# A change to a kernel

A Trainium2 kernel in raw Bass for eight cores. Each change is traced through the code before it is run; then its result is given, and at the end why.

## The inputs

From the reference program:

~~~python
kernel_name = 'mk_recurrent_d1_jaxref_1024_0d6967'
def setup_inputs(seed: int = 0):
    np.random.seed(seed)
    _w = jnp.asarray
    def _L0_attn_setup():
        import jax, jax.numpy as jnp
        import numpy as np
        import math
        D_MODEL = 1024
        N_HEADS = 16
        D_HEAD = D_MODEL // N_HEADS
        DECAY_MAX = 0.99
        LN_EPS = 1e-05
        def _decay_mask(S):
            i = jnp.arange(S, dtype=jnp.float32)[:, None]
            j = jnp.arange(S, dtype=jnp.float32)[None, :]
            diff = i - j
            return jnp.where(diff >= 0, jnp.power(jnp.float32(DECAY_MAX), diff), 0.0)
        key = jax.random.key(seed)
        ks = jax.random.split(key, 12)
        B, S = (2, 2048)
        x = jax.random.normal(ks[0], (B, S, D_MODEL), dtype=jnp.float32)
        def w(k):
            return jax.random.normal(k, (D_MODEL, D_MODEL), dtype=jnp.float32) * 0.02
        return {'x': x, 'Wq': w(ks[1]), 'bq': jnp.zeros((D_MODEL,), jnp.float32), 'Wk': w(ks[2]), 'bk': jnp.zeros((D_MODEL,), jnp.float32), 'Wv': w(ks[3]), 'bv': jnp.zeros((D_MODEL,), jnp.float32), 'Wg': w(ks[4]), 'bg': jnp.zeros((D_MODEL,), jnp.float32), 'Wo': w(ks[5]), 'bo': jnp.zeros((D_MODEL,), jnp.float32), 'gamma': jnp.ones((D_MODEL,), jnp.float32), 'beta': jnp.zeros((D_MODEL,), jnp.float32)}
    _L0_attn_in = _L0_attn_setup()
    def _L0_ffn_setup():
        import jax, jax.numpy as jnp
        import numpy as np
        N_EMBD = 1024
        N_STATE = 4096
        key = jax.random.key(seed)
        k_x, k_w1, k_b1, k_w2, k_b2 = jax.random.split(key, 5)
        x = jax.random.normal(k_x, (4, 2048, N_EMBD), dtype=jnp.float32)
        w1 = jax.random.normal(k_w1, (N_EMBD, N_STATE), dtype=jnp.float32) * (1.0 / np.sqrt(N_EMBD))
        b1 = jax.random.normal(k_b1, (N_STATE,), dtype=jnp.float32) * 0.02
        w2 = jax.random.normal(k_w2, (N_STATE, N_EMBD), dtype=jnp.float32) * (1.0 / np.sqrt(N_STATE))
        b2 = jax.random.normal(k_b2, (N_EMBD,), dtype=jnp.float32) * 0.02
        return {'x': x, 'w1': w1, 'b1': b1, 'w2': w2, 'b2': b2}
    _L0_ffn_in = _L0_ffn_setup()
    _d = {
        "L0_attn_x": _L0_attn_in["x"],
        "L0_attn_Wq": _L0_attn_in["Wq"],
        "L0_attn_bq": _L0_attn_in["bq"],
        "L0_attn_Wk": _L0_attn_in["Wk"],
        "L0_attn_bk": _L0_attn_in["bk"],
        "L0_attn_Wv": _L0_attn_in["Wv"],
        "L0_attn_bv": _L0_attn_in["bv"],
        "L0_attn_Wg": _L0_attn_in["Wg"],
        "L0_attn_bg": _L0_attn_in["bg"],
        "L0_attn_Wo": _L0_attn_in["Wo"],
        "L0_attn_bo": _L0_attn_in["bo"],
        "L0_attn_gamma": _L0_attn_in["gamma"],
        "L0_attn_beta": _L0_attn_in["beta"],
        "L0_ffn_w1": _L0_ffn_in["w1"],
        "L0_ffn_b1": _L0_ffn_in["b1"],
        "L0_ffn_w2": _L0_ffn_in["w2"],
        "L0_ffn_b2": _L0_ffn_in["b2"],
    }
    _x0 = _d["L0_attn_x"]
    _d["L0_attn_x"] = jax.random.normal(jax.random.fold_in(jax.random.key(seed), 1), (2, 8192, 1024), dtype=_x0.dtype)
    del _x0
    return _d
~~~

## The kernel

This version passes the check below. Parts that the changes do not touch are left out, as marked.

~~~python
import numpy as np
import ml_dtypes
from contextlib import ExitStack
import concourse.bass as bass
import concourse.mybir as mybir
from concourse.bass_utils import run_bass_kernel_spmd
F32 = mybir.dt.float32
BF16 = mybir.dt.bfloat16
I32 = mybir.dt.int32
AF = mybir.ActivationFunctionType
ALU = mybir.AluOpType
D = 0.99
SEG = 2048
PRE = 3072
CH = 128
NC = SEG // CH
NPT = PRE // 128
NPP = NPT // 2
DM = 1024
NDM = DM // 128
NH, DH = 16, 64
NP = NH // 2
DFF = 4096
NDH = DFF // 128
EPS = 1e-5
MAGIC = 0x5f3759df
D128 = float(D ** 128)
NGF = 4
C_SQ, C_SUM, C_KD, C_EPS, C_BQ, C_BK, C_B1, C_TRI, C_ID = 0, 26, 27, 28, 29, 37, 45, 77, 205
NCC = C_ID + 64
def build_nc():
    nc = bass.Bass("TRN2", target_bir_lowering=False, dynamic_dma_scratch_size=8192)
    xseg = nc.dram_tensor("xseg", [128, NC * DM], F32, kind="ExternalInput")
    xpre = nc.dram_tensor("xpre", [128, NPT * DM], F32, kind="ExternalInput")
    cst = nc.dram_tensor("cst", [128, NCC], F32, kind="ExternalInput")
    Wq = nc.dram_tensor("Wq", [128, NDM * DM], F32, kind="ExternalInput")
    Wk = nc.dram_tensor("Wk", [128, NDM * DM], F32, kind="ExternalInput")
    Wv = nc.dram_tensor("Wv", [128, NDM * DM], F32, kind="ExternalInput")
    Wg = nc.dram_tensor("Wg", [128, NDM * DM], F32, kind="ExternalInput")
    Wo = nc.dram_tensor("Wo", [128, NDM * DM], F32, kind="ExternalInput")
    w1 = nc.dram_tensor("w1", [128, NDH * DM], F32, kind="ExternalInput")
    w2 = nc.dram_tensor("w2", [128, NDH * DM], F32, kind="ExternalInput")
    bkv = nc.dram_tensor("bkv", [128, 2 * DM], F32, kind="ExternalInput")
    bgb = nc.dram_tensor("bgb", [128, 3 * DM], F32, kind="ExternalInput")
    bob = nc.dram_tensor("bob", [128, DM], F32, kind="ExternalInput")
    b2b = nc.dram_tensor("b2b", [128, DM], F32, kind="ExternalInput")
    out = nc.dram_tensor("out", [SEG, DM], F32, kind="ExternalOutput")
    s_scr = nc.dram_tensor("s_scr", [SEG, DM], F32, kind="Internal")
    w1b = nc.dram_tensor("w1b", [128, 24 * DM], BF16, kind="Internal")
    w2b = nc.dram_tensor("w2b", [128, NDH * DM], BF16, kind="Internal")
    st = ExitStack()
    def SB(name, shape, dtype):
        return st.enter_context(nc.sbuf_tensor(name, shape, dtype))
    def PS(name, n):
        return st.enter_context(nc.psum_tensor(name, [128, n], F32))
    def SEM(name):
        return st.enter_context(nc.semaphore(name))
    W3 = SB("W3", [128, 24576], BF16)
    WGO = SB("WGO", [128, 16384], BF16)
    W1A = SB("W1A", [128, 8192], BF16)
    xnT = SB("xnT", [128, 16384], BF16)
    AB = SB("AB", [128, 16384], BF16)
    HB = SB("HB", [128, 16384], BF16)
    EB = SB("EB", [128, 5120], F32)
    cS = SB("cS", [128, NCC], F32)
# ... lines 66 to 75 left out
    ident = cS[:, C_ID:C_ID + 64].bitcast(BF16)
    tri4 = cS[:, C_TRI:C_TRI + 128].unsqueeze(1).broadcast_to([128, 4, 128])
    def Wv_(dm, c0, n): return W3[:, 1024 * dm + c0:1024 * dm + c0 + n]
    def Wk_(dm, c0, n): return W3[:, 8192 + 1024 * dm + c0:8192 + 1024 * dm + c0 + n]
    def Wq_(dm, c0, n): return W3[:, 16384 + 1024 * dm + c0:16384 + 1024 * dm + c0 + n]
    def Wg_(dm, c0, n): return WGO[:, 1024 * dm + c0:1024 * dm + c0 + n]
    def Wo_(dm, c0, n): return WGO[:, 8192 + 1024 * dm + c0:8192 + 1024 * dm + c0 + n]
    def XH(j, c0, n):
        if j < 8:
            return W3[:, 16384 + 1024 * j + c0:16384 + 1024 * j + c0 + n]
        return WGO[:, 1024 * (j - 8) + c0:1024 * (j - 8) + c0 + n]
    def MS(at, c0, n): return W1A[:, 1024 * at + c0:1024 * at + c0 + n]
    def w1_(k, dm):
        if k < 8:
            return W1A[:, 1024 * k + 128 * dm:1024 * k + 128 * dm + 128]
        return W3[:, 1024 * (k - 8) + 128 * dm:1024 * (k - 8) + 128 * dm + 128]
    def w2_(lt, c0):
        if lt < 16:
            return WGO[:, 1024 * lt + c0:1024 * lt + c0 + 512]
        return AB[:, 1024 * (lt - 16) + c0:1024 * (lt - 16) + c0 + 512]
    def xnT_(dm, t0, n):
        return xnT[:, 2048 * dm + t0:2048 * dm + t0 + n]
    xnT3 = xnT[:, :].rearrange("p (d n) -> p d n", n=2048)
    MS3 = W1A[:, :].rearrange("p (b n) -> p b n", n=1024)
    Qb = [AB[:, 0:1024], AB[:, 1024:2048]]
    Kt = [AB[:, 2048:3072], AB[:, 3072:4096]]
    Kpad = AB[:, 4096:6144]
    Kp4 = Kpad.rearrange("p (h two n) -> p h two n", two=2, n=128)
    Vb = [AB[:, 6144:7168], AB[:, 7168:8192]]
    Pb = [AB[:, 8192:8704], AB[:, 8704:9216]]
    xnb = AB[:, 9216:10240]
    Gb = AB[:, 10240:12288].bitcast(F32)
    GG = AB[:, 14336:16384].bitcast(F32)
# ... lines 109 to 115 left out
    sstg = [EB[:, 1024:2048], AB[:, 12288:14336].bitcast(F32)]
    As = EB[:, 2048:2560].bitcast(BF16)
    AsT = EB[:, 2560:3072].bitcast(BF16)
    S = EB[:, 3072:3584]
    S3 = S.rearrange("p (h n) -> p h n", n=64)
    Sbd = EB[:, 3584:4096].bitcast(BF16)
    Sbd3 = Sbd.rearrange("p (h n) -> p h n", n=128)
    boS = EB[:, 4096:5120]
    xpb = ([HB[:, 4096:8192].bitcast(F32), HB[:, 0:4096].bitcast(F32)]
           + [AB[:, 4096 * k:4096 * k + 4096].bitcast(F32) for k in range(4)]
           + [EB[:, 0:2048], EB[:, 2048:4096]]
           + [xnT[:, 4096 * k:4096 * k + 4096].bitcast(F32) for k in range(4)])
    TP = [AB[:, 10240 + 1024 * k:11264 + 1024 * k] for k in range(6)] + [
# ... lines 129 to 136 left out
    ring = [PS("ring%d" % k, 512) for k in range(4)]
    psc = PS("psc", 1024)
    pR = PS("pR", 1024)
    ringb = [k[:, :].bitcast(BF16) for k in ring]
    bank = [ring[0][:, :], ring[1][:, :], ring[2][:, :], ring[3][:, :],
            psc[:, 0:512], psc[:, 512:1024], pR[:, 0:512], pR[:, 512:1024]]
    (U_K0, U_K1, U_G0, U_G1, U_V0, U_V1, U_Q0, U_AT, U_Q1, U_XT, U_KT, U_O0, U_O1) = range(13)
    def slot(i, u):
        return (13 * i + u) % 4
    def hslot(k):
        return (13 * NC + (k + 4 if k < 2 else k + 5 if k < 3 else k + 7 if k < 6
                           else k + 8 if k < 7 else k + 10)) % 4
    l_cst, l_bkv, l_bg, l_bo = SEM("consts_in"), SEM("bkv_in"), SEM("bgb_in"), SEM("bo_in")
    l_b2 = SEM("b2_in")
    l_xp = [SEM("xpre%d_in" % k) for k in range(NPP)]
    l_x0 = SEM("xpre_first_in")
    l_xs = [SEM("xseg0_in"), SEM("xseg1_in")]
    l_wv, l_wk, l_wq, l_wg, l_wo = (SEM("wv_in"), SEM("wk_in"), SEM("wq_in"), SEM("wg_in"),
                                    SEM("wo_in"))
    l_w1a, l_w1c, l_w2c = SEM("w1a_in"), SEM("w1_cast"), SEM("w2_cast")
    l_w1r, l_w2g, l_w2o, l_w2h = SEM("w1r_in"), SEM("w2g_in"), SEM("w2o_in"), SEM("w2h_in")
    l_ss = [SEM("s0_stored"), SEM("s1_stored")]
# ... lines 159 to 167 left out
    p_o = SEM("o_summed")
    p_sc, p_pv = SEM("scores_summed"), SEM("retained_summed")
    p_su = SEM("su_summed")
    p_kt, p_xt, p_at = SEM("k_transposed"), SEM("xn_transposed"), SEM("as_transposed")
# ... lines 172 to 178 left out
    d_zs, d_tp = SEM("z_ready"), SEM("tp_evicted")
    d_bk = SEM("bkd_ready")
    d_k, d_v, d_g = SEM("k_ready"), SEM("v_ready"), SEM("g_evicted")
    d_m = SEM("masked")
    d_su = SEM("state_ready")
    d_t, d_as = SEM("centred"), SEM("as_ready")
# ... lines 185 to 187 left out
    a_xn, a_xt, a_at = SEM("xn_ready"), SEM("xnT_ready"), SEM("asT_ready")
    a_q, a_kt, a_sb, a_sig, a_o = (SEM("q_ready"), SEM("kpad_ready"), SEM("sbd_ready"),
                                   SEM("sigmoid_ready"), SEM("o_evicted"))
    a_h, a_th = SEM("gelu_ready"), SEM("tanh_ready")
    g_ms, g_mb = SEM("zeroed"), SEM("mb_ready")
    g_gg, g_gb, g_s = SEM("gg_ready"), SEM("gb_ready"), SEM("s_ready")
    def sp_prog(e):
        def xpre_pair(pr):
            e.dma_start(out=xpb[pr], in_=xpre[:, 2048 * pr:2048 * pr + 2048]
                        ).then_inc(l_xp[pr], 16)
# ... lines 198 to 202 left out
        def x_chunk(c):
            e.dma_start(out=xg[c % 2], in_=xseg[:, 1024 * c:1024 * c + 1024]
                        ).then_inc(l_xs[c % 2], 16)
        e.wait_ge(a_xh, 2)
        x_chunk(0)
        x_chunk(1)
        e.wait_ge(a_xn, 1)
        x_chunk(2)
        for i in range(NC + 2):
            if i + 3 < NC:
                e.wait_ge(a_xn, i + 2)
                x_chunk(i + 3)
            if i == NC:
                e.wait_ge(p_q, 2 * NC)
                e.wait_ge(l_w1c, 16 * 6)
                e.dma_start(out=W3[:, :], in_=w1b[:, :]).then_inc(l_w1r, 16)
                e.wait_ge(p_g, 2 * NC)
                e.wait_ge(l_w2c, 16 * 8)
                e.dma_start(out=WGO[:, 0:8192], in_=w2b[:, 0:8192]).then_inc(l_w2g, 16)
            if i >= 2:
                o = i - 2
                e.wait_ge(g_s, o + 1)
                e.dma_start(out=s_scr[128 * o:128 * o + 128, :], in_=sstg[o % 2]).then_inc(l_ss[o % 2], 16)
        e.wait_ge(d_as, NC)
        e.wait_ge(p_pv, 4 * NC)
        e.wait_ge(l_ss[1], 8 * NC)
        e.dma_start(out=AB[:, :], in_=w2b[:, 16384:32768]).then_inc(l_w2h, 16)
        e.wait_ge(p_o, 2 * NC)
        e.dma_start(out=WGO[:, 8192:16384], in_=w2b[:, 8192:16384]).then_inc(l_w2o, 16)
        e.wait_ge(a_sb, 2 * NC)
        e.dma_start(out=b2S, in_=b2b[:, :]).then_inc(l_b2, 16)
        e.wait_ge(l_ss[0], 8 * NC)
        def again(q):
            n, c0 = q // 2, 512 * (q % 2)
            e.dma_start(out=xF[q % 2], in_=xseg[:, 1024 * n + c0:1024 * n + c0 + 512]
                        ).then_inc(l_x[q % 2], 16)
            e.dma_start(out=sF[q % 2], in_=s_scr[128 * n:128 * n + 128, c0:c0 + 512]
                        ).then_inc(l_s[q % 2], 16)
# ... lines 241 to 251 left out
    def pool_prog(e):
# ... lines 253 to 257 left out
        e.tensor_copy(mB.rearrange("p (d n) -> p d n", n=128),
                      mcol[:, :].unsqueeze(2).broadcast_to([128, NDM, 128])).then_inc(g_mb, 1)
        e.wait_ge(g_mb, 1)
        e.memset(Sbd, 0.0).then_inc(g_ms, 1)
        e.wait_ge(g_ms, 1)
        e.memset(Kp4[0:64, :, 1, :], 0.0).then_inc(g_ms, 1)
        e.wait_ge(g_ms, 2)
        e.memset(Kp4[64:128, :, 0, :], 0.0).then_inc(g_ms, 1)
        e.wait_ge(p_m, 7)
        e.dma_start(out=W3[:, 16384:24576], in_=Wq[:, :]).then_inc(l_wq, 16)
        e.dma_start(out=WGO[:, 0:8192], in_=Wg[:, :]).then_inc(l_wg, 16)
        e.dma_start(out=HB[:, 10240:16384].bitcast(F32), in_=bgb[:, :]).then_inc(l_bg, 16)
        e.dma_start(out=WGO[:, 8192:16384], in_=Wo[:, :]).then_inc(l_wo, 16)
        e.dma_start(out=boS, in_=bob[:, :]).then_inc(l_bo, 16)
        e.wait_ge(p_tp, 8)
        e.dma_start(out=W1A[:, :], in_=w1[:, 0:8192]).then_inc(l_w1a, 16)
        e.wait_ge(l_bg, 16)
        e.wait_ge(g_ms, 3)
        for i in range(1, NC + 2):
            a, o = i - 1, i - 2
            if a < NC:
# ... lines 279 to 284 left out
                e.tensor_tensor(GG, Gb, gmS, ALU.mult).then_inc(g_gg, 1)
                e.wait_ge(g_gg, a + 1)
                e.tensor_tensor(Gb, Gb, btS, ALU.mult).then_inc(g_gb, 1)
            if 1 <= i <= 6:
                k = i - 1
                e.dma_start(out=w1b[:, 4096 * k:4096 * k + 4096],
                            in_=w1[:, 8192 + 4096 * k:12288 + 4096 * k]).then_inc(l_w1c, 16)
            elif i <= 14:
                k = i - 7
                e.dma_start(out=w2b[:, 4096 * k:4096 * k + 4096],
                            in_=w2[:, 4096 * k:4096 * k + 4096]).then_inc(l_w2c, 16)
            if o >= 0:
# ... lines 297 to 301 left out
    BN = [1, 1, 2, 4, 4, 4, 4, 2, 2]
    B0 = [sum(BN[:b]) for b in range(len(BN))]
    def dve_prog(v):
        nch = [0]
        def step(ins):
            nch[0] += 1
            ins.then_inc(d_ch, 1)
        def after_step():
            v.wait_ge(d_ch, nch[0])
        def bn(src, k):
            step(v.bn_stats(bnst[:, 12 * k:12 * k + 6], src[:, 0:512]))
            step(v.bn_stats(bnst[:, 12 * k + 6:12 * k + 12], src[:, 512:1024]))
            after_step()
            step(v.bn_aggr(mv[:, 2 * k:2 * k + 2], bnst[:, 12 * k:12 * k + 12]))
        def var_of(k, n):
            return mv[:, 2 * k:2 * (k + n)].rearrange("p (t two) -> p t two", two=2)[:, :, 1:2]
        def mean_of(k, n):
            return mv[:, 2 * k:2 * (k + n)].rearrange("p (t two) -> p t two", two=2)[:, :, 0:1]
# ... lines 320 to 424 left out
        for ns in range(2):
# ... lines 426 to 445 left out
        for hh in range(2):
# ... lines 447 to 451 left out
        def K(c):
            for ns in range(2):
                v.wait_ge(p_k, 2 * c + ns + 1)
                if c == 0:
                    v.wait_ge(d_bk, 1)
                if c >= 2:
                    v.wait_ge(p_su, 2 * (c - 1))
                v.scalar_tensor_tensor(Kt[c % 2][:, 512 * ns:512 * ns + 512],
                                       ring[slot(c, U_K0 + ns)][:, :], cS[:, C_KD:C_KD + 1],
                                       bkd[:, 512 * ns:512 * ns + 512], ALU.mult, ALU.add
                                       ).then_inc(d_k, 1)
        def V(c, ns):
            v.wait_ge(p_v, 2 * c + ns + 1)
            if c >= 2:
                v.wait_ge(p_su, 2 * (c - 1))
            v.tensor_tensor(Vb[c % 2][:, 512 * ns:512 * ns + 512], ring[slot(c, U_V0 + ns)][:, :],
                            bvB[:, 512 * ns:512 * ns + 512], ALU.add).then_inc(d_v, 1)
        def G(c, ns):
            if ns == 0 and c >= 1:
                v.wait_ge(d_as, c)
            v.wait_ge(p_g, 2 * c + ns + 1)
            if c == 0:
                v.wait_ge(l_bg, 16)
            v.tensor_tensor(Gb[:, 512 * ns:512 * ns + 512], ring[slot(c + 1, U_G0 + ns)][:, :],
                            bgS[:, 512 * ns:512 * ns + 512], ALU.add).then_inc(d_g, 1)
        def mask(a, b):
            v.wait_ge(p_sc, 4 * a + b + 1)
            if 4 * a + b >= 2:
                v.wait_ge(p_pv, 4 * a + b - 1)
            v.tensor_tensor(Pb[b % 2].rearrange("p (h n) -> p h n", n=128),
                            psc[:, 512 * (b % 2):512 * (b % 2) + 512].rearrange(
                                "p (h n) -> p h n", n=128),
                            tri4, ALU.mult).then_inc(d_m, 1)
        def r_stats(a, ns):
            v.wait_ge(p_pv, 4 * a + 2 * ns + 2)
            step(v.bn_stats(bnst[:, 108 + 6 * ns:114 + 6 * ns], pR[:, 512 * ns:512 * ns + 512]))
        def x_stats(c):
            v.wait_ge(l_xs[c % 2], 16 * (c // 2 + 1))
            bn(xg[c % 2], 8)
            after_step()
            step(v.tensor_scalar(vE[:, 8:9], mv[:, 17:18], EPS, None, ALU.add))
        def x_scale(c):
            cs = slice(NPT + c, NPT + c + 1)
            step(v.tensor_copy(scA[:, cs], nY[:, 8:9]))
            v.scalar_tensor_tensor(biA[:, cs], mv[:, 16:17], -1.0, nY[:, 8:9],
                                   ALU.mult, ALU.mult).then_inc(d_ln, 1)
        def r_scale(k):
            after_step()
            step(v.bn_aggr(mv[:, 18:20], bnst[:, 108:120]))
            after_step()
            step(v.tensor_tensor(vE[:, 9:10], mv[:, 19:20], cS[:, C_EPS:C_EPS + 1], ALU.add))
            rsqrt(slice(k, 10))
        def state(a):
            for hh in range(2):
                r0 = 64 * hh
                v.wait_ge(p_su, 2 * a + 2)
                v.wait_ge(a_sb, 2 * a + 2)
                v.scalar_tensor_tensor(S3[r0:r0 + 64], S3[r0:r0 + 64], D128,
                                       psc3[r0:r0 + 64, :, r0:r0 + 64], ALU.mult, ALU.add
                                       ).then_inc(d_su, 1)
        def late(a):
            v.wait_ge(g_gg, a + 1)
            v.scalar_tensor_tensor(tS, pR[:, :], mv[:, 18:19], GG, ALU.subtract, ALU.mult
                                   ).then_inc(d_t, 1)
            v.wait_ge(d_t, a + 1)
            v.wait_ge(g_gb, a + 1)
            if a >= 1:
                v.wait_ge(p_at, a)
            v.scalar_tensor_tensor(As, tS, nY[:, 9:10], Gb, ALU.mult, ALU.add
                                   ).then_inc(d_as, 1)
        K(0)
        v.wait_ge(p_s0, 1)
        after_step()
        for hh in range(2):
# ... lines 526 to 575 left out
    def act_prog(a):
        def xnorm(c):
            a.wait_ge(d_ln, c + 1)
            if c >= 1:
                a.wait_ge(p_xt, c)
            a.activation(xnb, xg[c % 2], AF.Identity, bias=biA[:, NPT + c:NPT + c + 1],
                         scale=scA[:, NPT + c:NPT + c + 1]).then_inc(a_xn, 1)
        def xT(c):
            a.wait_ge(p_xt, c + 1)
            a.copy(xnT3[:, :, 128 * c:128 * c + 128],
                   ringb[slot(c - 1, U_XT)].rearrange("p (d n) -> p d n", n=128)
                   ).then_inc(a_xt, 1)
        def Q(c, half):
            a.wait_ge(p_q, 2 * c + half + 1)
            if c >= 2:
                a.wait_ge(p_pv, 4 * (c - 1))
            for f in range(4 * half, 4 * half + 4):
                k = a.activation(Qb[c % 2][:, 128 * f:128 * f + 128],
                                 ring[slot(c, [U_Q0, U_Q1][half])]
                                 [:, 128 * (f % 4):128 * (f % 4) + 128],
                                 AF.Identity, bias=cS[:, C_BQ + f:C_BQ + f + 1])
            k.then_inc(a_q, 1)
        def KT(c):
            a.wait_ge(p_kt, c + 1)
            if c == 0:
                a.wait_ge(g_ms, 3)
            else:
                a.wait_ge(p_sc, 4 * c)
            src = ringb[slot(c, U_KT)].rearrange("p (h n) -> p h n", n=128)
            a.copy(Kp4[0:64, :, 0, :], src[0:64]).then_inc(a_kt, 1)
            a.copy(Kp4[64:128, :, 1, :], src[64:128]).then_inc(a_kt, 1)
        def sbd(c):
            a.wait_ge(d_su, 2 * c + 2)
            if c == 0:
                a.wait_ge(g_ms, 1)
            else:
                a.wait_ge(p_pv, 4 * c)
            for hh in range(2):
                r0 = 64 * hh
                a.activation(Sbd3[r0:r0 + 64, :, r0:r0 + 64], S3[r0:r0 + 64], AF.Copy,
                             scale=D128).then_inc(a_sb, 1)
        def sig(c):
            for ns in range(2):
                a.wait_ge(d_g, 2 * c + ns + 1)
                g = Gb[:, 512 * ns:512 * ns + 512]
                a.activation(g, g, AF.Sigmoid).then_inc(a_sig, 1)
        def asT(o, k):
            a.wait_ge(p_at, o + 1)
            if o >= 1:
                a.wait_ge(p_o, 2 * o)
            a.copy(AsT, ringb[k]).then_inc(a_at, 1)
        def O(o, ns, k):
            a.wait_ge(p_o, 2 * o + ns + 1)
            if o >= 2 and ns == 0:
                a.wait_ge(l_ss[o % 2], 16 * (o // 2))
            a.copy(sstg[o % 2][:, 512 * ns:512 * ns + 512], ring[k][:, :]).then_inc(a_o, 1)
        def gelu(g, lt):
            k = 32 * g + lt
            a.wait_ge(p_h, k + 1)
            if lt == 0 and g >= 1:
                a.wait_ge(p_y, 8 * g)
            if k == 8:
                a.wait_ge(d_g, 2 * NC)
                a.wait_ge(g_gb, NC)
            a.activation(HB[:, 512 * lt:512 * lt + 512], ring[hslot(k)][:, :], AF.Gelu,
                         bias=cS[:, C_B1 + lt:C_B1 + lt + 1]).then_inc(a_h, 1)
# ... lines 642 to 676 left out
               bank[3].bitcast(BF16)[:, 384:640].rearrange("p (b n) -> p b n", n=128))
        a.copy(MS(7, 768, 128), bank[3].bitcast(BF16)[:, 640:768]).then_inc(a_pe, 1)
        xnorm(0)
        xT(0)
        xnorm(1)
        Q(0, 0)
        Q(0, 1)
        xT(1)
        KT(0)
        sbd(0)
        for i in range(1, NC):
            o = i - 2
            if i + 1 < NC:
                xnorm(i + 1)
            sig(i - 1)
            Q(i, 0)
            if o >= 0:
                asT(o, slot(i, U_AT))
            Q(i, 1)
            if i + 1 < NC:
                xT(i + 1)
            KT(i)
            if o >= 0:
                O(o, 0, slot(i, U_O0))
                O(o, 1, slot(i, U_O1))
# ... lines 702 to 728 left out
    def pe_prog(t):
        def mm(o, l, r, start, stop):
            return t.matmul(o, l, r, start=start, stop=stop, skip_group_check=True)
# ... lines 732 to 752 left out
        def turn(at, bk, k0):
            for k, bt in enumerate(range(at + 1, NDM)):
                i = t.transpose(bank[bk].bitcast(BF16)[:, 128 * (k0 + k):128 * (k0 + k) + 128],
                                MS(at, 128 * bt, 128), ident)
            i.then_inc(p_tr, 1)
# ... lines 758 to 778 left out
        for ns in range(2):
            for at in range(NDM):
                i = mm(bank[ns], mB[:, 128 * at:128 * at + 128], Wv_(at, 512 * ns, 512),
                       at == 0, at == NDM - 1)
            i.then_inc(p_z, 1)
        def xT(c):
            t.wait_ge(a_xn, c + 1)
            if c == 0:
                t.wait_ge(d_zs, 2)
            else:
                t.wait_ge(d_v, 2 * c)
            k = ringb[slot(c - 1, U_XT)]
            for dm in range(NDM):
                i = t.transpose(k[:, 128 * dm:128 * dm + 128], xnb[:, 128 * dm:128 * dm + 128],
                                ident)
            i.then_inc(p_xt, 1)
        for n in range(NDM):
            at = 7 - n
# ... lines 797 to 808 left out
                           bt == 0, bt == NDM - 1)
            i.then_inc(p_tp, 1)
            if n == 4:
                xT(0)
        def K(c):
            t.wait_ge(a_xt, c + 1)
            for ns in range(2):
                if c == 0:
                    t.wait_ge(l_wk, 16)
                elif ns == 1:
                    t.wait_ge(a_kt, 2 * c)
                for dm in range(NDM):
                    i = mm(ring[slot(c, U_K0 + ns)][:, :], xnT_(dm, 128 * c, 128),
                           Wk_(dm, 512 * ns, 512), dm == 0, dm == NDM - 1)
                i.then_inc(p_k, 1)
        def V(c, ns):
            t.wait_ge(d_k, 2 * c + ns + 1)
            for dm in range(NDM):
                i = mm(ring[slot(c, U_V0 + ns)][:, :], xnT_(dm, 128 * c, 128),
                       Wv_(dm, 512 * ns, 512), dm == 0, dm == NDM - 1)
            i.then_inc(p_v, 1)
        def Q(c, half):
            if c == 0:
                t.wait_ge(l_wq, 16)
            if half == 1:
                t.wait_ge(d_v, 2 * c + 1)
            elif c >= 1:
                t.wait_ge(d_g, 2 * c - 1)
            for f in range(4 * half, 4 * half + 4):
                for dm in range(NDM):
                    i = mm(ring[slot(c, [U_Q0, U_Q1][half])]
                           [:, 128 * (f % 4):128 * (f % 4) + 128],
                           Wq_(dm, 128 * f, 128), xnT_(dm, 128 * c, 128), dm == 0, dm == NDM - 1)
            i.then_inc(p_q, 1)
        def G(c, ns):
            for dm in range(NDM):
                i = mm(ring[slot(c + 1, U_G0 + ns)][:, :], xnT_(dm, 128 * c, 128),
                       Wg_(dm, 512 * ns, 512), dm == 0, dm == NDM - 1)
            i.then_inc(p_g, 1)
        def KT(c):
            t.wait_ge(d_k, 2 * c + 2)
            t.wait_ge(a_q, 2 * c + 1)
            k = ringb[slot(c, U_KT)]
            for hp in range(NP):
                i = t.transpose(k[:, 128 * hp:128 * hp + 128],
                                Kt[c % 2][:, 128 * hp:128 * hp + 128], ident)
            i.then_inc(p_kt, 1)
        def scores(a, b):
            if b == 0:
                t.wait_ge(a_q, 2 * a + 2)
                t.wait_ge(a_kt, 2 * a + 2)
                t.wait_ge(d_su, 2 * a + 2)
            elif b >= 2:
                t.wait_ge(d_m, 4 * a + b - 1)
            for h in range(4 * b, 4 * b + 4):
                c0 = 512 * (b % 2) + 128 * (h % 4)
                i = mm(psc[:, c0:c0 + 128], Kpad[:, 128 * h:128 * h + 128],
                       Qb[a % 2][:, 128 * (h // 2):128 * (h // 2) + 128], True, True)
            i.then_inc(p_sc, 1)
        def retained(a, b):
            if b == 0:
                t.wait_ge(a_sb, 2 * a + 2)
                t.wait_ge(d_v, 2 * a + 2)
                if a >= 1:
                    t.wait_ge(d_t, a)
            for hp in (2 * b, 2 * b + 1):
                mm(pR[:, 128 * hp:128 * hp + 128], Qb[a % 2][:, 128 * hp:128 * hp + 128],
                   Sbd[:, 128 * hp:128 * hp + 128], hp % 4 == 0, False)
            t.wait_ge(d_m, 4 * a + b + 1)
            for h in range(4 * b, 4 * b + 4):
                i = mm(pR[:, 64 * h:64 * h + 64], Pb[b % 2][:, 128 * (h % 4):128 * (h % 4) + 128],
                       Vb[a % 2][:, 64 * h:64 * h + 64], False, True)
            i.then_inc(p_pv, 1)
        def su(a):
            t.wait_ge(d_m, 4 * a + 4)
            for hp in range(NP):
                i = mm(psc[:, 128 * hp:128 * hp + 128], Kt[a % 2][:, 128 * hp:128 * hp + 128],
                       Vb[a % 2][:, 128 * hp:128 * hp + 128], True, True)
                if hp % 4 == 3:
                    i.then_inc(p_su, 1)
        def asT(o, k):
            t.wait_ge(d_as, o + 1)
            for dm in range(NDM):
                i = t.transpose(ringb[k][:, 128 * dm:128 * dm + 128],
                                As[:, 128 * dm:128 * dm + 128], ident)
            i.then_inc(p_at, 1)
        def O(o, ns, k):
            t.wait_ge(a_at, o + 1)
            if o == 0:
                t.wait_ge(l_wo, 16)
            for dm in range(NDM):
                i = mm(ring[k][:, :], AsT[:, 128 * dm:128 * dm + 128], Wo_(dm, 512 * ns, 512),
                       dm == 0, dm == NDM - 1)
            i.then_inc(p_o, 1)
# ... lines 903 to 905 left out
        for hp in range(NP):
# ... lines 907 to 909 left out
        i.then_inc(p_s0, 1)
        V(0, 0)
        V(0, 1)
        Q(0, 0)
        Q(0, 1)
        xT(1)
        KT(0)
        t.wait_ge(l_wg, 16)
        for i in range(1, NC):
            a, o = i - 1, i - 2
            K(i)
            scores(a, 0)
            if i >= 3:
                t.wait_ge(a_o, 2 * (i - 3) + 1)
            elif i == 2:
                t.wait_ge(d_g, 2)
            G(a, 0)
            scores(a, 1)
            if i >= 3:
                t.wait_ge(a_o, 2 * (i - 3) + 2)
            else:
                t.wait_ge(a_q, 2 * i)
            G(a, 1)
            V(i, 0)
            retained(a, 0)
# ... lines 935 to 937 left out
            scores(a, 3)
            Q(i, 0)
            retained(a, 2)
            if o >= 0:
                t.wait_ge(d_g, 2 * i)
                asT(o, slot(i, U_AT))
            Q(i, 1)
            retained(a, 3)
            if i + 1 < NC:
                xT(i + 1)
            KT(i)
            su(a)
            if o >= 0:
                O(o, 0, slot(i, U_O0))
                t.wait_ge(a_q, 2 * i + 2)
                O(o, 1, slot(i, U_O1))
        def H(g, lt):
            for dm in range(NDM):
                i = mm(ring[hslot(32 * g + lt)][:, :], w1_(lt, dm), xnT_(dm, 512 * g, 512),
                       dm == 0, dm == NDM - 1)
            i.then_inc(p_h, 1)
# ... lines 959 to 965 left out
        retained(a, 0)
        scores(a, 2)
        t.wait_ge(l_w1a, 16)
        t.wait_ge(d_v, 2 * NC)
        H(0, 0)
        retained(a, 1)
        scores(a, 3)
        t.wait_ge(a_kt, 2 * NC)
        H(0, 1)
        retained(a, 2)
        t.wait_ge(d_g, 2 * NC)
# ... lines 977 to 980 left out
        O(NC - 2, 0, slot(NC, 8))
        t.wait_ge(a_h, 2)
        O(NC - 2, 1, slot(NC, 9))
        t.wait_ge(a_at, NC - 1)
        H(0, 3)
        t.wait_ge(a_h, 3)
        H(0, 4)
# ... lines 988 to 994 left out
        O(NC - 1, 0, slot(NC, 15))
        t.wait_ge(a_h, 6)
        O(NC - 1, 1, slot(NC, 16))
        t.wait_ge(a_at, NC)
        H(0, 7)
        t.wait_ge(l_w1r, 16)
        t.wait_ge(a_h, 7)
# ... lines 1002 to 1039 left out
def _pm(a, nt, n):
    return np.ascontiguousarray(
        np.asarray(a, np.float32).reshape(nt, 128, n)
        .transpose(1, 0, 2).reshape(128, nt * n))
def _host_consts():
    j = np.arange(128, dtype=np.float64)
    kd = D ** (128 - j)
    tri = (np.arange(128)[None, :] >= np.arange(128)[:, None]).astype(np.float32)
    ident = np.eye(128, dtype=ml_dtypes.bfloat16).view(np.float32)
    return kd[:, None], EPS * 64.0 * kd[:, None] ** 2, tri, ident
def shared_inputs(inputs):
    f32 = np.float32
    def rows(*vs):
        v = np.concatenate([np.asarray(v, f32).reshape(-1) for v in vs])
        return np.ascontiguousarray(np.broadcast_to(v[None, :], (128, v.size)))
    w1 = np.asarray(inputs["L0_ffn_w1"], f32).reshape(NDM, 128, NDH, 128)
# ... lines 1056 to 1061 left out
        w1=np.ascontiguousarray(w1.transpose(1, 2, 0, 3).reshape(128, NDH * DM)),
# ... lines 1063 to 1080 left out
    kd, eps, tri, ident = _host_consts()
    def colT(v, nt):
        return np.asarray(v, f32).reshape(nt, 128).T
# ... lines 1084 to 1089 left out
    m.update(xseg=_pm(xseg, NC, DM), xpre=_pm(xpre, NPT, DM),
             cst=np.ascontiguousarray(cst, dtype=f32))
    return m
def kernel(**inputs):
    shared = shared_inputs(inputs)
    in_maps = [core_inputs(inputs, core, shared) for core in range(8)]
    nc = build_nc()
    res = run_bass_kernel_spmd(nc, in_maps, core_ids=list(range(8)))
    shards = [res.results[i]["out"] for i in range(8)]
    full = np.concatenate(shards, axis=0).reshape(2, 8192, 1024)
    return np.ascontiguousarray(full.astype(np.float32))
# ... lines 1101 to 1117 left out
~~~

## The check

Each version is built for the chip and then run in the instruction-level simulator with its race detector on. The run must end, and the outputs must be finite and agree with the reference within bounds. A version can fail by a data race, a semaphore race, a deadlock, NaN or inf, wrong values, a read of memory that it has not written, or a refusal by the build. The simulator fills memory that was never written with NaN and refuses most reads of bytes that still belong to an earlier tile.

## Change 1, to the kernel above

~~~diff
--- before.py
+++ after.py
@@ -97,10 +97,10 @@
         return xnT[:, 2048 * dm + t0:2048 * dm + t0 + n]
     xnT3 = xnT[:, :].rearrange("p (d n) -> p d n", n=2048)
     MS3 = W1A[:, :].rearrange("p (b n) -> p b n", n=1024)
-    Qb = [AB[:, 0:1024], AB[:, 1024:2048]]
+    Qp = [HB[:, 0:2048], AB[:, 0:2048]]
+    Qp4 = [k.rearrange("p (h two n) -> p h two n", two=2, n=128) for k in Qp]
     Kt = [AB[:, 2048:3072], AB[:, 3072:4096]]
-    Kpad = AB[:, 4096:6144]
-    Kp4 = Kpad.rearrange("p (h two n) -> p h two n", two=2, n=128)
+    KT_ = [AB[:, 4096:5120], AB[:, 5120:6144]]
     Vb = [AB[:, 6144:7168], AB[:, 7168:8192]]
     Pb = [AB[:, 8192:8704], AB[:, 8704:9216]]
     xnb = AB[:, 9216:10240]
@@ -118,8 +118,7 @@
     AsT = EB[:, 2560:3072].bitcast(BF16)
     S = EB[:, 3072:3584]
     S3 = S.rearrange("p (h n) -> p h n", n=64)
-    Sbd = EB[:, 3584:4096].bitcast(BF16)
-    Sbd3 = Sbd.rearrange("p (h n) -> p h n", n=128)
+    Sb = EB[:, 3584:3840].bitcast(BF16)
     boS = EB[:, 4096:5120]
     xpb = ([HB[:, 4096:8192].bitcast(F32), HB[:, 0:4096].bitcast(F32)]
            + [AB[:, 4096 * k:4096 * k + 4096].bitcast(F32) for k in range(4)]
@@ -140,16 +139,19 @@
     ringb = [k[:, :].bitcast(BF16) for k in ring]
     bank = [ring[0][:, :], ring[1][:, :], ring[2][:, :], ring[3][:, :],
             psc[:, 0:512], psc[:, 512:1024], pR[:, 0:512], pR[:, 512:1024]]
-    (U_K0, U_K1, U_G0, U_G1, U_V0, U_V1, U_Q0, U_AT, U_Q1, U_XT, U_KT, U_O0, U_O1) = range(13)
+    (U_K0, U_K1, U_G0, U_G1, U_V0, U_V1, U_Q0, U_Q1, U_O0, U_O1) = range(10)
     def slot(i, u):
-        return (13 * i + u) % 4
+        return (10 * i + u) % 4
     def hslot(k):
-        return (13 * NC + (k + 4 if k < 2 else k + 5 if k < 3 else k + 7 if k < 6
+        return (10 * NC + (k + 4 if k < 2 else k + 5 if k < 3 else k + 7 if k < 6
                            else k + 8 if k < 7 else k + 10)) % 4
     l_cst, l_bkv, l_bg, l_bo = SEM("consts_in"), SEM("bkv_in"), SEM("bgb_in"), SEM("bo_in")
     l_b2 = SEM("b2_in")
     l_xp = [SEM("xpre%d_in" % k) for k in range(NPP)]
     l_x0 = SEM("xpre_first_in")
+    l_xt = SEM("xnT_turned")
+    l_kt = SEM("kT_turned")
+    l_at = SEM("asT_turned")
     l_xs = [SEM("xseg0_in"), SEM("xseg1_in")]
     l_wv, l_wk, l_wq, l_wg, l_wo = (SEM("wv_in"), SEM("wk_in"), SEM("wq_in"), SEM("wg_in"),
                                     SEM("wo_in"))
@@ -208,7 +210,18 @@
         x_chunk(1)
         e.wait_ge(a_xn, 1)
         x_chunk(2)
-        for i in range(NC + 2):
+        for i in range(NC + 3):
+            if 2 <= i <= NC - 1:
+                o = i - 2
+                e.wait_ge(d_as, o + 1)
+                e.wait_ge(p_o, 2 * o)
+                e.dma_start(out=AsT.rearrange("p (d n) -> p d n", n=128), in_=As, transpose=True
+                            ).then_inc(l_at, 16)
+                if i + 1 < NC:
+                    c = i + 1
+                    e.wait_ge(a_xn, c + 1)
+                    e.dma_start(out=xnT3[:, :, 128 * c:128 * c + 128], in_=xnb, transpose=True
+                                ).then_inc(l_xt, 16)
             if i + 3 < NC:
                 e.wait_ge(a_xn, i + 2)
                 x_chunk(i + 3)
@@ -216,20 +229,27 @@
                 e.wait_ge(p_q, 2 * NC)
                 e.wait_ge(l_w1c, 16 * 6)
                 e.dma_start(out=W3[:, :], in_=w1b[:, :]).then_inc(l_w1r, 16)
+            if i >= 3:
+                o = i - 3
+                e.wait_ge(g_s, o + 1)
+                e.dma_start(out=s_scr[128 * o:128 * o + 128, :], in_=sstg[o % 2]
+                            ).then_inc(l_ss[o % 2], 16)
+            if 2 <= i <= NC - 1:
+                e.wait_ge(d_k, 2 * i + 2)
+                e.wait_ge(p_sc, 4 * (i - 1))
+                e.dma_start(out=KT_[i % 2].rearrange("p (d n) -> p d n", n=128), in_=Kt[i % 2],
+                            transpose=True).then_inc(l_kt, 16)
+            if i == NC:
                 e.wait_ge(p_g, 2 * NC)
                 e.wait_ge(l_w2c, 16 * 8)
                 e.dma_start(out=WGO[:, 0:8192], in_=w2b[:, 0:8192]).then_inc(l_w2g, 16)
-            if i >= 2:
-                o = i - 2
-                e.wait_ge(g_s, o + 1)
-                e.dma_start(out=s_scr[128 * o:128 * o + 128, :], in_=sstg[o % 2]).then_inc(l_ss[o % 2], 16)
         e.wait_ge(d_as, NC)
         e.wait_ge(p_pv, 4 * NC)
         e.wait_ge(l_ss[1], 8 * NC)
         e.dma_start(out=AB[:, :], in_=w2b[:, 16384:32768]).then_inc(l_w2h, 16)
         e.wait_ge(p_o, 2 * NC)
         e.dma_start(out=WGO[:, 8192:16384], in_=w2b[:, 8192:16384]).then_inc(l_w2o, 16)
-        e.wait_ge(a_sb, 2 * NC)
+        e.wait_ge(a_sb, NC)
         e.dma_start(out=b2S, in_=b2b[:, :]).then_inc(l_b2, 16)
         e.wait_ge(l_ss[0], 8 * NC)
         def again(q):
@@ -258,11 +278,12 @@
         e.tensor_copy(mB.rearrange("p (d n) -> p d n", n=128),
                       mcol[:, :].unsqueeze(2).broadcast_to([128, NDM, 128])).then_inc(g_mb, 1)
         e.wait_ge(g_mb, 1)
-        e.memset(Sbd, 0.0).then_inc(g_ms, 1)
-        e.wait_ge(g_ms, 1)
-        e.memset(Kp4[0:64, :, 1, :], 0.0).then_inc(g_ms, 1)
-        e.wait_ge(g_ms, 2)
-        e.memset(Kp4[64:128, :, 0, :], 0.0).then_inc(g_ms, 1)
+        for k in range(2):
+            if k == 1:
+                e.wait_ge(g_ms, 2)
+            e.memset(Qp4[k][0:64, :, 1, :], 0.0).then_inc(g_ms, 1)
+            e.wait_ge(g_ms, 2 * k + 1)
+            e.memset(Qp4[k][64:128, :, 0, :], 0.0).then_inc(g_ms, 1)
         e.wait_ge(p_m, 7)
         e.dma_start(out=W3[:, 16384:24576], in_=Wq[:, :]).then_inc(l_wq, 16)
         e.dma_start(out=WGO[:, 0:8192], in_=Wg[:, :]).then_inc(l_wg, 16)
@@ -270,9 +291,8 @@
         e.dma_start(out=WGO[:, 8192:16384], in_=Wo[:, :]).then_inc(l_wo, 16)
         e.dma_start(out=boS, in_=bob[:, :]).then_inc(l_bo, 16)
         e.wait_ge(p_tp, 8)
-        e.dma_start(out=W1A[:, :], in_=w1[:, 0:8192]).then_inc(l_w1a, 16)
         e.wait_ge(l_bg, 16)
-        e.wait_ge(g_ms, 3)
+        e.wait_ge(g_ms, 4)
         for i in range(1, NC + 2):
             a, o = i - 1, i - 2
             if a < NC:
@@ -285,12 +305,14 @@
                 e.tensor_tensor(GG, Gb, gmS, ALU.mult).then_inc(g_gg, 1)
                 e.wait_ge(g_gg, a + 1)
                 e.tensor_tensor(Gb, Gb, btS, ALU.mult).then_inc(g_gb, 1)
-            if 1 <= i <= 6:
-                k = i - 1
+            if i == 2:
+                e.dma_start(out=W1A[:, :], in_=w1[:, 0:8192]).then_inc(l_w1a, 16)
+            elif 3 <= i <= 8:
+                k = i - 3
                 e.dma_start(out=w1b[:, 4096 * k:4096 * k + 4096],
                             in_=w1[:, 8192 + 4096 * k:12288 + 4096 * k]).then_inc(l_w1c, 16)
-            elif i <= 14:
-                k = i - 7
+            if 8 <= i <= 15:
+                k = i - 8
                 e.dma_start(out=w2b[:, 4096 * k:4096 * k + 4096],
                             in_=w2[:, 4096 * k:4096 * k + 4096]).then_inc(l_w2c, 16)
             if o >= 0:
@@ -505,7 +527,7 @@
             for hh in range(2):
                 r0 = 64 * hh
                 v.wait_ge(p_su, 2 * a + 2)
-                v.wait_ge(a_sb, 2 * a + 2)
+                v.wait_ge(a_sb, a + 1)
                 v.scalar_tensor_tensor(S3[r0:r0 + 64], S3[r0:r0 + 64], D128,
                                        psc3[r0:r0 + 64, :, r0:r0 + 64], ALU.mult, ALU.add
                                        ).then_inc(d_su, 1)
@@ -515,8 +537,10 @@
                                    ).then_inc(d_t, 1)
             v.wait_ge(d_t, a + 1)
             v.wait_ge(g_gb, a + 1)
-            if a >= 1:
-                v.wait_ge(p_at, a)
+            if a == NC - 1:
+                v.wait_ge(p_at, 1)
+            elif a >= 1:
+                v.wait_ge(l_at, 16 * a)
             v.scalar_tensor_tensor(As, tS, nY[:, 9:10], Gb, ALU.mult, ALU.add
                                    ).then_inc(d_as, 1)
         K(0)
@@ -576,53 +600,46 @@
     def act_prog(a):
         def xnorm(c):
             a.wait_ge(d_ln, c + 1)
-            if c >= 1:
+            if c >= 4:
+                a.wait_ge(l_xt, 16 * (c - 3))
+            elif c >= 1:
                 a.wait_ge(p_xt, c)
             a.activation(xnb, xg[c % 2], AF.Identity, bias=biA[:, NPT + c:NPT + c + 1],
                          scale=scA[:, NPT + c:NPT + c + 1]).then_inc(a_xn, 1)
-        def xT(c):
+        def xT(c, k):
             a.wait_ge(p_xt, c + 1)
             a.copy(xnT3[:, :, 128 * c:128 * c + 128],
-                   ringb[slot(c - 1, U_XT)].rearrange("p (d n) -> p d n", n=128)
-                   ).then_inc(a_xt, 1)
+                   ringb[k].rearrange("p (d n) -> p d n", n=128)).then_inc(a_xt, 1)
         def Q(c, half):
+            if c == 0 and half == 0:
+                a.wait_ge(g_ms, 4)
             a.wait_ge(p_q, 2 * c + half + 1)
             if c >= 2:
                 a.wait_ge(p_pv, 4 * (c - 1))
             for f in range(4 * half, 4 * half + 4):
-                k = a.activation(Qb[c % 2][:, 128 * f:128 * f + 128],
-                                 ring[slot(c, [U_Q0, U_Q1][half])]
-                                 [:, 128 * (f % 4):128 * (f % 4) + 128],
-                                 AF.Identity, bias=cS[:, C_BQ + f:C_BQ + f + 1])
+                for hh in range(2):
+                    r0 = 64 * hh
+                    k = a.activation(Qp4[c % 2][r0:r0 + 64, f, hh, :],
+                                     ring[slot(c, U_Q0 + half)]
+                                     [r0:r0 + 64, 128 * (f % 4):128 * (f % 4) + 128],
+                                     AF.Identity, bias=cS[r0:r0 + 64, C_BQ + f:C_BQ + f + 1])
             k.then_inc(a_q, 1)
         def KT(c):
             a.wait_ge(p_kt, c + 1)
-            if c == 0:
-                a.wait_ge(g_ms, 3)
-            else:
-                a.wait_ge(p_sc, 4 * c)
-            src = ringb[slot(c, U_KT)].rearrange("p (h n) -> p h n", n=128)
-            a.copy(Kp4[0:64, :, 0, :], src[0:64]).then_inc(a_kt, 1)
-            a.copy(Kp4[64:128, :, 1, :], src[64:128]).then_inc(a_kt, 1)
+            a.copy(KT_[c % 2], ringb[slot(c, U_O1)]).then_inc(a_kt, 1)
         def sbd(c):
             a.wait_ge(d_su, 2 * c + 2)
-            if c == 0:
-                a.wait_ge(g_ms, 1)
-            else:
+            if c >= 1:
                 a.wait_ge(p_pv, 4 * c)
-            for hh in range(2):
-                r0 = 64 * hh
-                a.activation(Sbd3[r0:r0 + 64, :, r0:r0 + 64], S3[r0:r0 + 64], AF.Copy,
-                             scale=D128).then_inc(a_sb, 1)
+            a.activation(Sb, S, AF.Copy, scale=D128).then_inc(a_sb, 1)
         def sig(c):
             for ns in range(2):
                 a.wait_ge(d_g, 2 * c + ns + 1)
                 g = Gb[:, 512 * ns:512 * ns + 512]
                 a.activation(g, g, AF.Sigmoid).then_inc(a_sig, 1)
         def asT(o, k):
-            a.wait_ge(p_at, o + 1)
-            if o >= 1:
-                a.wait_ge(p_o, 2 * o)
+            a.wait_ge(p_at, o - NC + 3)
+            a.wait_ge(p_o, 2 * o)
             a.copy(AsT, ringb[k]).then_inc(a_at, 1)
         def O(o, ns, k):
             a.wait_ge(p_o, 2 * o + ns + 1)
@@ -677,11 +694,11 @@
                bank[3].bitcast(BF16)[:, 384:640].rearrange("p (b n) -> p b n", n=128))
         a.copy(MS(7, 768, 128), bank[3].bitcast(BF16)[:, 640:768]).then_inc(a_pe, 1)
         xnorm(0)
-        xT(0)
+        xT(0, 0)
         xnorm(1)
+        xT(1, slot(0, U_O0))
         Q(0, 0)
         Q(0, 1)
-        xT(1)
         KT(0)
         sbd(0)
         for i in range(1, NC):
@@ -689,13 +706,12 @@
             if i + 1 < NC:
                 xnorm(i + 1)
             sig(i - 1)
+            if i == 1:
+                xT(2, slot(1, U_O0))
             Q(i, 0)
-            if o >= 0:
-                asT(o, slot(i, U_AT))
             Q(i, 1)
-            if i + 1 < NC:
-                xT(i + 1)
-            KT(i)
+            if i == 1:
+                KT(1)
             if o >= 0:
                 O(o, 0, slot(i, U_O0))
                 O(o, 1, slot(i, U_O1))
@@ -781,16 +797,11 @@
                 i = mm(bank[ns], mB[:, 128 * at:128 * at + 128], Wv_(at, 512 * ns, 512),
                        at == 0, at == NDM - 1)
             i.then_inc(p_z, 1)
-        def xT(c):
+        def xT(c, k):
             t.wait_ge(a_xn, c + 1)
-            if c == 0:
-                t.wait_ge(d_zs, 2)
-            else:
-                t.wait_ge(d_v, 2 * c)
-            k = ringb[slot(c - 1, U_XT)]
             for dm in range(NDM):
-                i = t.transpose(k[:, 128 * dm:128 * dm + 128], xnb[:, 128 * dm:128 * dm + 128],
-                                ident)
+                i = t.transpose(ringb[k][:, 128 * dm:128 * dm + 128],
+                                xnb[:, 128 * dm:128 * dm + 128], ident)
             i.then_inc(p_xt, 1)
         for n in range(NDM):
             at = 7 - n
@@ -809,14 +820,18 @@
                            bt == 0, bt == NDM - 1)
             i.then_inc(p_tp, 1)
             if n == 4:
-                xT(0)
+                t.wait_ge(d_zs, 1)
+                xT(0, 0)
         def K(c):
-            t.wait_ge(a_xt, c + 1)
+            if c <= 2:
+                t.wait_ge(a_xt, c + 1)
+            else:
+                t.wait_ge(l_xt, 16 * (c - 2))
             for ns in range(2):
                 if c == 0:
                     t.wait_ge(l_wk, 16)
-                elif ns == 1:
-                    t.wait_ge(a_kt, 2 * c)
+                else:
+                    t.wait_ge(a_q, 2 * c - 1 + ns)
                 for dm in range(NDM):
                     i = mm(ring[slot(c, U_K0 + ns)][:, :], xnT_(dm, 128 * c, 128),
                            Wk_(dm, 512 * ns, 512), dm == 0, dm == NDM - 1)
@@ -830,13 +845,11 @@
         def Q(c, half):
             if c == 0:
                 t.wait_ge(l_wq, 16)
-            if half == 1:
-                t.wait_ge(d_v, 2 * c + 1)
-            elif c >= 1:
-                t.wait_ge(d_g, 2 * c - 1)
+            else:
+                t.wait_ge(d_g, 2 * c - 1 + half)
             for f in range(4 * half, 4 * half + 4):
                 for dm in range(NDM):
-                    i = mm(ring[slot(c, [U_Q0, U_Q1][half])]
+                    i = mm(ring[slot(c, U_Q0 + half)]
                            [:, 128 * (f % 4):128 * (f % 4) + 128],
                            Wq_(dm, 128 * f, 128), xnT_(dm, 128 * c, 128), dm == 0, dm == NDM - 1)
             i.then_inc(p_q, 1)
@@ -847,33 +860,35 @@
             i.then_inc(p_g, 1)
         def KT(c):
             t.wait_ge(d_k, 2 * c + 2)
-            t.wait_ge(a_q, 2 * c + 1)
-            k = ringb[slot(c, U_KT)]
+            t.wait_ge(d_v, 2 * c + 2)
             for hp in range(NP):
-                i = t.transpose(k[:, 128 * hp:128 * hp + 128],
+                i = t.transpose(ringb[slot(c, U_O1)][:, 128 * hp:128 * hp + 128],
                                 Kt[c % 2][:, 128 * hp:128 * hp + 128], ident)
             i.then_inc(p_kt, 1)
         def scores(a, b):
             if b == 0:
                 t.wait_ge(a_q, 2 * a + 2)
-                t.wait_ge(a_kt, 2 * a + 2)
+                if a < 2:
+                    t.wait_ge(a_kt, a + 1)
+                else:
+                    t.wait_ge(l_kt, 16 * (a - 1))
                 t.wait_ge(d_su, 2 * a + 2)
             elif b >= 2:
                 t.wait_ge(d_m, 4 * a + b - 1)
-            for h in range(4 * b, 4 * b + 4):
-                c0 = 512 * (b % 2) + 128 * (h % 4)
-                i = mm(psc[:, c0:c0 + 128], Kpad[:, 128 * h:128 * h + 128],
-                       Qb[a % 2][:, 128 * (h // 2):128 * (h // 2) + 128], True, True)
+            for hp in (2 * b, 2 * b + 1):
+                c0 = 512 * (b % 2) + 256 * (hp % 2)
+                i = mm(psc[:, c0:c0 + 256], KT_[a % 2][:, 128 * hp:128 * hp + 128],
+                       Qp[a % 2][:, 256 * hp:256 * hp + 256], True, True)
             i.then_inc(p_sc, 1)
         def retained(a, b):
             if b == 0:
-                t.wait_ge(a_sb, 2 * a + 2)
+                t.wait_ge(a_sb, a + 1)
                 t.wait_ge(d_v, 2 * a + 2)
                 if a >= 1:
                     t.wait_ge(d_t, a)
-            for hp in (2 * b, 2 * b + 1):
-                mm(pR[:, 128 * hp:128 * hp + 128], Qb[a % 2][:, 128 * hp:128 * hp + 128],
-                   Sbd[:, 128 * hp:128 * hp + 128], hp % 4 == 0, False)
+            for h in range(4 * b, 4 * b + 4):
+                mm(pR[:, 64 * h:64 * h + 64], Qp[a % 2][:, 128 * h:128 * h + 128],
+                   Sb[:, 64 * (h // 2):64 * (h // 2) + 64], h % 8 == 0, False)
             t.wait_ge(d_m, 4 * a + b + 1)
             for h in range(4 * b, 4 * b + 4):
                 i = mm(pR[:, 64 * h:64 * h + 64], Pb[b % 2][:, 128 * (h % 4):128 * (h % 4) + 128],
@@ -893,7 +908,10 @@
                                 As[:, 128 * dm:128 * dm + 128], ident)
             i.then_inc(p_at, 1)
         def O(o, ns, k):
-            t.wait_ge(a_at, o + 1)
+            if o >= NC - 2:
+                t.wait_ge(a_at, o - NC + 3)
+            else:
+                t.wait_ge(l_at, 16 * (o + 1))
             if o == 0:
                 t.wait_ge(l_wo, 16)
             for dm in range(NDM):
@@ -910,9 +928,10 @@
         i.then_inc(p_s0, 1)
         V(0, 0)
         V(0, 1)
+        t.wait_ge(d_v, 1)
+        xT(1, slot(0, U_O0))
         Q(0, 0)
         Q(0, 1)
-        xT(1)
         KT(0)
         t.wait_ge(l_wg, 16)
         for i in range(1, NC):
@@ -921,14 +940,14 @@
             scores(a, 0)
             if i >= 3:
                 t.wait_ge(a_o, 2 * (i - 3) + 1)
-            elif i == 2:
-                t.wait_ge(d_g, 2)
+            else:
+                t.wait_ge(a_xt, i + 1)
             G(a, 0)
             scores(a, 1)
             if i >= 3:
                 t.wait_ge(a_o, 2 * (i - 3) + 2)
             else:
-                t.wait_ge(a_q, 2 * i)
+                t.wait_ge(a_kt, i)
             G(a, 1)
             V(i, 0)
             retained(a, 0)
@@ -938,18 +957,16 @@
             scores(a, 3)
             Q(i, 0)
             retained(a, 2)
-            if o >= 0:
-                t.wait_ge(d_g, 2 * i)
-                asT(o, slot(i, U_AT))
             Q(i, 1)
             retained(a, 3)
-            if i + 1 < NC:
-                xT(i + 1)
-            KT(i)
             su(a)
-            if o >= 0:
+            t.wait_ge(d_v, 2 * i + 1)
+            if i == 1:
+                xT(2, slot(1, U_O0))
+                KT(1)
+            else:
                 O(o, 0, slot(i, U_O0))
-                t.wait_ge(a_q, 2 * i + 2)
+                t.wait_ge(d_v, 2 * i + 2)
                 O(o, 1, slot(i, U_O1))
         def H(g, lt):
             for dm in range(NDM):
@@ -966,11 +983,11 @@
         retained(a, 0)
         scores(a, 2)
         t.wait_ge(l_w1a, 16)
-        t.wait_ge(d_v, 2 * NC)
+        t.wait_ge(a_q, 2 * NC - 1)
         H(0, 0)
         retained(a, 1)
         scores(a, 3)
-        t.wait_ge(a_kt, 2 * NC)
+        t.wait_ge(a_q, 2 * NC)
         H(0, 1)
         retained(a, 2)
         t.wait_ge(d_g, 2 * NC)
@@ -981,7 +998,7 @@
         O(NC - 2, 0, slot(NC, 8))
         t.wait_ge(a_h, 2)
         O(NC - 2, 1, slot(NC, 9))
-        t.wait_ge(a_at, NC - 1)
+        t.wait_ge(a_at, 1)
         H(0, 3)
         t.wait_ge(a_h, 3)
         H(0, 4)
@@ -995,7 +1012,7 @@
         O(NC - 1, 0, slot(NC, 15))
         t.wait_ge(a_h, 6)
         O(NC - 1, 1, slot(NC, 16))
-        t.wait_ge(a_at, NC)
+        t.wait_ge(a_at, 2)
         H(0, 7)
         t.wait_ge(l_w1r, 16)
         t.wait_ge(a_h, 7)
~~~

### Trace

1. Hunks in order.
- Buffers: `Qb` becomes `Qp` (HB 0:2048 and AB 0:2048, padded with zeros). `Kpad` becomes `KT_` (AB 4096:5120 and 5120:6144). `Sbd` becomes `Sb` (EB 3584:3840).
- PSUM: 13 units become 10, so `slot` and `hslot` change. New semaphores are `l_xt`, `l_kt`, `l_at`.
- SP: the loop has NC+3 trips. It adds DMA transposes of As (o=0..13), xnb (c=3..15) and Kt (i=2..15). The s stores move one trip later, and `a_sb` is waited at NC.
- Pool: four memsets of `Qp`; `w1a`, `w1c` and `w2c` are shifted.
- DVE: `state` waits `a_sb` a+1, and `late` waits `l_at` or `p_at`.
- ACT: `xnorm`, `xT`, `Q`, `KT`, `sbd` and `asT` are rewritten and reordered.
- PE: the waits of xT, K, Q, KT, scores, retained and O change, as do the main loop and the tail.

2. Ring slots. With b = 2i mod 4, the units are K0 b, K1 b+1, G b+2 and b+3, V b and b+1, Q b+2 and b+3, O b and b+1.
- K(i) overwrites Q(i-1): `a_q, 2 * c - 1 + ns` gives 2i-1 and 2i, which match.
- G over O(i-3): `a_o` 2(i-3)+1 and +2. For i=1,2 it is `a_xt` i+1 and `a_kt` i, matching xT(i) in U_O0 and KT(i-1 or 1) in U_O1.
- V waits `d_k`. Q waits `d_g` 2c-1+half, which is G(c-1,half). O0 and O1 wait `d_v` 2i+1 and 2i+2.
- Trip 15 has b=2, so Q is in banks 0 and 1. H(0,0) in bank 0 waits `a_q` 31 and H(0,1) in bank 1 waits `a_q` 32. 10·16 and 13·16 are both 0 mod 4, so the tail slots are unchanged. No bank collision is left in the main loop.

3. Prologue banks. xT(0) goes into bank 0 after `d_zs` 1 instead of 2. K(0) second half writes bank 1 and Q(0,1) writes bank 3. The PE lines between (797 to 808, 903 to 909) are left out, so what orders those two after the last prologue readers cannot be read here. No fault is shown.

4. Arithmetic of the padded Q. Head h=2f+hh sits at columns 256f+128hh, rows 64hh onward; the other 64 rows are zeroed by Pool. `scores` with KT_ block hp and 256 columns therefore gives two heads, 128 queries each, the layout that `mask` reads. `retained` multiplies head h by `Sb[:, 64 * (h // 2)...]`; the zero rows drop the partner head. Start is at h=0 and h=8, the first matmul of each pR bank. Later heads find clear bits and overwrite, and the P·V matmul then adds, which agrees with the Trainium skill's page "PSUM — Partial Sum Buffer".

5. Who fills `Qp` first? Memsets raise `g_ms` to 1, 2, 3, 4 with waits 1, 2, 3 between. ACT `Q(0,0)` waits `g_ms` 4, and PE then waits `a_q`. HB 0:2048 is xpb[1] earlier; the Pool waits ahead of the memsets and the place of `mB` are left out, so that part rests on unseen lines.

6. Does gelu overwrite a live `Qp[0]`? gelu lt=0..3 writes HB 0:2048. Chunk 14 is the last even chunk and its `retained(14,3)` is issued on PE in trip 15, before H(0,0). Matmuls complete in program order and gelu waits `p_h`, so the bytes are free.

7. Deadlock. ACT trip 1 runs `xT(2)` before `Q(1,0)`. PE reaches xT(2) through Q(1,1), `su(0)` and `d_v` 3, none of which waits for `a_q` 3. SP trip 3 waits `d_as` 2, `p_o` 2, `a_xn` 5, `g_s` 1, `d_k` 8; K(3) waits `l_xt` 16, issued in SP trip 2. At the last trip, KT(15) waits `d_k` 32 and `p_sc` 56, and scores(15) waits `l_kt` 224 = 14·16. Fourteen transposes exist. The counts close, and no cycle shows.

8. Semaphore `l_xt`. The transpose of chunk 4 waits `a_xn` 5, and xnorm(4) waits `l_xt` 16. Only one transpose is ever outstanding on it; likewise later chunks.

9. Semaphore `l_at`. The transpose of As(o) waits `d_as` o+1, and `late(o)` waits `l_at` 16·o. The previous one has landed. Tail: PE makes asT(14) and asT(15), `p_at` and `a_at` reach 1 and 2, and late(15) waits `p_at` 1.

10. Semaphore `l_kt`. Is transpose 3 issued only after transpose 2 has landed? The only printed waiter is PE: `t.wait_ge(l_kt, 16 * (a - 1))` in scores(a,0), a≥2. Transpose 3 waits `d_k` 8 and `p_sc` 8. `p_sc` 8 is scores(1,3), which waits on no transpose (a<2 uses `a_kt`). `d_k` 8 comes from K(3), and PE issues K(3) before scores(2,0), the first wait on `l_kt`.

11. Other SP waits ahead of transpose 3: `d_as` 2 is late(1), needing retained(1), `l_at` 16, `g_gg` 2. `p_o` 2 and `g_s` 1 are O(0), in PE trip 2. `a_xn` 5 needs `l_xt` 16 and `d_ln` 5. None of their printed waits leads to scores(2,0). The DVE loop order (lines 526 to 575, left out) could, by placing mask(2,0) before late(1) or x_scale(4).

12. What follows if it does not. Two 128-partition transposes on `l_kt` are in flight, and scores(2,0) waiting for 16 can be met partly by increments of transpose 3. The Trainium skill's page "DMA: Bandwidth & Descriptors" says two DMAs in flight sharing one semaphore make such a wait pass early, and that completion is not FIFO per issuing engine. A middle trip repeats it: transpose 9 needs K(9) and scores(7), while scores(8) alone waits `l_kt` 112.

13. Buffer reuse around KT_ and Kt. `KT_[i%2]` is rewritten after `p_sc` 4(i-1), that is scores(i-2), which is sufficient. Kt[c%2] is rewritten after `p_su` 2(c-1); su(c-2) follows scores(c-2) on PE and hence its `l_kt` wait, provided that wait is sound.

14. Transpose form: source [128,1024] bf16, destination SBUF [128,8,128], issued from SP, one stream. Dtype, partitions and the issuing engine are legal by the skill; whether the builder takes the three-dimensional destination is not stated.

15. Weighing. Slots, counts and arithmetic close. `l_kt` is the one new semaphore whose successive increments the printed waits do not order against its waiter; sharing one count between transposes i and i+1 is the first fault expected. The forecast is a semaphore race at scores(2,0), with doubt because the DVE loop order is unseen.

Verdict before the run: it fails with a semaphore race (chance of passing: 42 in 100).

### Result

The version failed with a semaphore race.

~~~text
SemaphoreRace: SP (I-9613) increments semaphore 119:kT_turned from 16 to 32 and is not ordered after PE (I-1392)'s wait for it >= 16, which can be met by SP (I-9601) (incremented it to 16) and also by this update: on hardware the wait may pass after either.
~~~

## Trying a fix

Steps 10 and 12 found this. `kT_turned` is `l_kt`; PE's wait is scores(2,0)'s, I-9601 is the transpose of `Kt` for chunk 2, and I-9613 that for chunk 3. SP must see each transpose's full count before issuing the next on `l_kt`.

~~~diff
--- before.py
+++ after.py
@@ -238,4 +238,6 @@
                 e.wait_ge(d_k, 2 * i + 2)
                 e.wait_ge(p_sc, 4 * (i - 1))
+                if i >= 3:
+                    e.wait_ge(l_kt, 16 * (i - 2))
                 e.dma_start(out=KT_[i % 2].rearrange("p (d n) -> p d n", n=128), in_=Kt[i % 2],
                             transpose=True).then_inc(l_kt, 16)
~~~

Before transpose i, transposes 2 to i-1 have raised `l_kt` to 16(i-2), so the new wait is met by work already issued and adds no cycle. Each later increment then follows those that scores counts. `l_xt` and `l_at` already have such a chain through `xnorm` and `late`. The main risk is a second fault hidden by the early stop, likely in left-out prologue or tail lines, where `Qp[0]` in HB and the new bank order meet unseen readers. Chance of passing: 82 in 100.

The patched version passed the check.

The run confirms that the added wait on `l_kt` closes the fault in the simulator; the patched version was not run on a chip. It cures the fault, but SP now gives up having two `Kt` transposes in flight: it holds the next one, and the DMAs that come after it in its program, until the previous one has landed. "SP must see each transpose's full count" is too strong: an issue ordered after PE's wait in `scores` would also be safe. The feared prologue or tail fault did not show.

## Why change 1 failed

When DMAs each add 16 to one semaphore, an increment that a wait did not count is safe only when ordered after that wait or after the increments it counted. Before the change, PE transposed `Kt` and ACT's copies raised `a_kt` in program order. After it, SP issued the transpose for chunk 3 on `d_k` 8 and `p_sc` 8, which follow K(3) and scores(1,3), and neither comes after PE's wait in scores(2,0) or after the full count of the transpose for chunk 2. The Trainium skill's page "DMA: Bandwidth & Descriptors" says that completion is not FIFO per issuing engine. A chip could therefore read `KT_[0]` before it has fully landed (not run).

The trace in hindsight. The forecast was right by the right cause. Steps 10 and 12 decided it, and both hold. Steps 3 and 5 rested on left-out lines; the patched version's pass shows no fault there. Step 11 left the DVE loop order open, and the result settles it, since the reported pair is unordered. The pass also settles for the simulator the doubt of step 14 about the transpose's destination shape, as the patched version keeps that line. Step 13's proviso about the `l_kt` wait fails in the failing version and is met in the patched one.

To carry over. When successive DMAs count on one semaphore and a wait takes each count in turn, not only the total, check that each next issue is ordered after the wait for the previous count, or after that count's full arrival, and not merely after the instructions that fill its source and free its destination.
